# A change to a kernel

A Trainium2 kernel in raw Bass. Each change is traced through the code before it is run; then its result is given, and at the end why.

## The inputs

From the reference program:

~~~python
kernel_name = 'mk_adaln_d1_jaxref_r4_93bb07'
~~~

The reference program's inputs, by name, type and shape:

~~~text
L0_attn_x: float32 [4, 1024, 256]
L0_attn_Wq: float32 [256, 256]
L0_attn_Wk: float32 [256, 256]
L0_attn_Wv: float32 [256, 256]
L0_attn_Wo: float32 [256, 256]
L0_ffn_gate_w: float32 [16, 256]
L0_ffn_w_gate: float32 [16, 256, 128]
L0_ffn_w_up: float32 [16, 256, 128]
L0_ffn_w_down: float32 [16, 128, 256]
L0_ffn_ws_gate: float32 [256, 128]
L0_ffn_ws_up: float32 [256, 128]
L0_ffn_ws_down: float32 [128, 256]
L0_c: float32 [4, 256]
L0_wmod: float32 [256, 1536]
~~~

## The kernel

This version passes the check below. Parts that the changes do not touch are left out, as marked.

~~~python
from contextlib import ExitStack
import concourse.bass as bass
from concourse import mybir
ALU = mybir.AluOpType
ACT = mybir.ActivationFunctionType
AX = mybir.AxisListType
F32 = mybir.dt.float32
BF16 = mybir.dt.bfloat16
I32 = mybir.dt.int32
U32 = mybir.dt.uint32
ds = bass.ds
SP, PE = mybir.EngineType.SP, mybir.EngineType.PE
P = 128
MASKED = -1e30
EPS = 1e-5
SATURATED = 16.6355
UNROLL = 4
def bass_adaln_attention_moe(nc, x, wq, wk, wv, wo, gate_w, w_gate, w_up, w_down, ws_gate, ws_up,
                             ws_down, cond, w_mod, out):
    B, T, D = x.shape
# ... lines 21 to 28 left out
    TPB = T // P
    TILES = B * TPB
    GROUP = 4
# ... lines 32 to 57 left out
    with ExitStack() as ctx:
        def sb(name, shape, dt=F32):
            return ctx.enter_context(nc.sbuf_tensor(name, shape, dt))
# ... lines 61 to 77 left out
        minus_half = sb("minus_half", [P, 8])
# ... lines 79 to 92 left out
        w_route = sb("w_route", [P, C, NR])
        wsd_sb = sb("wsd_sb", [P, D])
        wsd_gated = sb("wsd_gated", [P, D])
        w_gu = sb("w_gu", [P, NE * C * 2 * M])
        w_dn = sb("w_dn", [P, NE * D])
        w_now = sb("w_now", [P, 2, C, 2 * M])
        cond_in = sb("cond_in", [B, D])
        cond_act = sb("cond_act", [B, D])
        cond_t = sb("cond_t", [P, C, B])
        wmod_sb = sb("wmod_sb", [P, C, 6 * D])
        wmod_flat = wmod_sb[:].rearrange("p c n -> p (c n)")
        kt_bd = wmod_flat[:, 0:H * P].rearrange("p (c i n) -> p c i n", c=C, i=CH)
        mod_col = sb("mod_col", [P, 2 * C * B])
        GA, SB_, CB, GB = range(4)
        def normed(b, n):
            last = TPB - 2 if b == 0 else TPB - 1
            return (slice(0, 2), slice(2, last), slice(TPB - 1, TPB), slice(last, TPB - 1))[n]
        def norm_of(b, j):
            return 0 if j < 2 else 2 if j == TPB - 1 else 3 if b == 0 and j == TPB - 2 else 1
        norms = ["a0", "00", "10", "a1", "30", "01", "20", "11"]
        for b in range(1, B):
            norms += [f"a{b + 1}", f"0{b + 1}", f"2{b}", f"1{b + 1}"] if b + 1 < B else [f"2{b}"]
        def scale_no(b, j):
# ... lines 116 to 121 stand in the diff
        sm_stats = sb("sm_stats", [2 * NB, 6])
        sm_mv = sb("sm_mv", [2 * NB, 2])
        sm_rstd = sb("sm_rstd", [2 * NB, 2])
        sm_h = sb("sm_h", [P, C, 2, B, SINKS])
        sm_q_t = sb("sm_q_t", [P, C, NB])
        sink_kt = sb("sink_kt", [P, C, CH, NB])
        sink_v = sb("sink_v", [H * SINKS, B * H * DA])
        sm_m = sb("sm_m", [NB, H])
        sm_p = sb("sm_p", [NB, B, H, SINKS])
        sm_pt = sb("sm_pt", [H * SINKS, B, NB])
        sm_r = sb("sm_r", [NB, H])
        sm_o = sb("sm_o", [NB, H, DH])
        sm_ot = sb("sm_ot", [P, C, NB])
        sm_ga = sb("sm_ga", [NB, D])
        at_stats = sb("at_stats", [P, 6])
        at_mv = sb("at_mv", [P, 2])
        at_rs = sb("at_rs", [P, 2])
        at_xn_sb = sb("at_xn_sb", [P, D])
        at_ht = sb("at_ht", [P, C, P])
        qt = sb("qt", [P, C, P])
        v_aug = sb("v_aug", [P, H, DA])
        m_sink = sb("m_sink", [P, H])
        m_win = sb("m_win", [P, H])
        less_sink = sb("less_sink", [P, H])
        less_max = sb("less_max", [P, H])
        p_sink = sb("p_sink", [P, H, SINKS])
        p_win = sb("p_win", [P, H, P])
        p_flat = p_win[:].rearrange("p h n -> p (h n)")
        mod = p_flat[0:B, 0:6 * D]
        pt_sink = sb("pt_sink", [H * SINKS, P])
        pt_win = sb("pt_win", [P, H, P])
        rden = sb("rden", [P, H])
        o_n = sb("o_n", [P, H, DH])
        o_t = sb("o_t", [P, C, P])
        o_g = sb("o_g", [P, D])
        sm_q = o_n[:].rearrange("p h s -> p (h s)")[0:NB, :]
        sm_x1 = o_g[0:NB, :]
        st = sb("st", [P, TPB, 6])
        mv = sb("mv", [P, TPB, 2])
# ... lines 161 to 166 stand in the diff
        sg = sb("sg", [P, UNROLL, M])
        act_sb = sb("act_sb", [P, UNROLL, M])
        act_t = sb("act_t", [P, UNROLL, P])
        logit = sb("logit", [P, TPB, NE])
        top_v = sb("top_v", [P, TPB, 8])
        top_i = sb("top_i", [P, TPB, 8], U32)
        top_if = sb("top_if", [P, GROUP, TOPK])
        hot = sb("hot", [P, TOPK, GROUP, NE])
        mask_b = sb("mask_b", [P, GROUP, NE], BF16)
        mask_sum = sb("mask_sum", [P, NE])
        counted_b = sb("counted_b", [P, HALVES + 1, NE], BF16)
        place = sb("place", [P, GROUP, NE])
        at_place = sb("at_place", [P, TOPK, GROUP, NE])
        slot_f = sb("slot_f", [P, TOPK, GROUP])
        slot_i = sb("slot_i", [P, TOPK, TPB], I32)
        val_all = sb("val_all", [P, TOPK, TILES])
        e_neg = sb("e_neg", [P, TOPK * TILES])
        score = sb("score", [P, TOPK, TILES])
        total = sb("total", [P, TILES])
        w_tok = sb("w_tok", [P, TOPK * TILES])
        tile_no = sb("tile_no", [P, 1])
        ones_row = sb("ones_row", [P, SEG])
        seg_step = sb("seg_step", [P, SEG])
# ... lines 190 to 222 left out
        got_mem = [h_flat[:, n * 1024:(n + 1) * 1024] for n in range(2)]
        got_mem += [wmod_flat[:, n * 1024:(n + 1) * 1024] for n in range(3)] + [pt_flat[:, 1024:2048]]
        RING = len(got_mem)
        got_mem = [got_mem[p % RING] for p in range(AHEAD)]
        got_mem += [w_gu[:, n * 1024:(n + 1) * 1024] for n in range(PAIRS - AHEAD)]
        got_pair = [m.rearrange("p (t n d) -> p t n d", t=PAIR, n=TOPK) for m in got_mem]
        LAG = 2 * UNROLL
        def half_loaded(h):
            started = lambda h: (h + 1) * PER_HALF + NE
            return started(h) if h >= FULL_BY else min(started(h) + EARLY, started(FULL_BY))
        def weigh_at(t):
            d, odd = divmod(t - half_loaded(0) - LAG - 2, 2)
            return d if d >= 0 and not odd and d < TILES else None
        KEEP = half_loaded(0) + 2 * LAG + UNROLL
        def first_bank(d):
            return bank[4] if d < HEAD else bank[d % 2]
        HEAD = sum(weigh_at(t) is not None for t in range(SURE))
        names = """
        ld_cond ld_wmod ld_small ld_wqk ld_wv ld_ws ld_exp pad_dmas
        const setup_ps cond_ready mod_rows mod_ready ld_wmod_rows ld_last
        col_ready mod_out mod_first mod_in sm_gate_sb
        sm_veps sm_rs sm_xnr sm_chain sm_hr sm_kqr sm_vr sm_ps sm_sub sm_exp sm_ptr
# ... lines 245 to 251 stand in the diff
        """.split()
        S = {n: sem(n) for n in names}
        COND_T, MOD_COLS, SMALL_T, MOD_GA_SB, MOD_CB_GB, SMALL_QK, SMALL_V, SMALL_GATE = range(1, 9)
        ld_x = [sem(f"ld_x{b}") for b in range(B)]
        (xt_in, ex_tr_ps, ex_ht, ex_gu_ps, ex_silu, ex_act_sb, ex_w, ex_y_ps, ex_y_sb, row_ready,
         y_out) = [
            [sem(f"{n}{k}") for k in range(UNROLL)] for n in """
            xt_in ex_tr_ps ex_ht ex_gu_ps ex_silu ex_act_sb ex_w ex_y_ps ex_y_sb row_ready
            y_out""".split()]
        scattered = [sem(f"scattered{j}") for j in range(0, TPB, 2)]
        got_in = [sem(f"got_in{r}") for r in range(RING)]
        got_late = sem("got_late")
        def got_sem(p):
            if p < AHEAD:
                return got_in[p % RING], 16 * PAIR * (p // RING + 1)
            if p == AHEAD:
                return got_late, 16 * PAIR
            return ld_x[p - AHEAD - 1], 32 + 16 * PAIR
        def got(d, n):
            return got_pair[d // PAIR][:, d % PAIR, n, :]
        def xcols(t):
            return xs[:, ds(t * D, D)]
# ... lines 274 to 293 left out
        def pad_experts(eng, engine, first):
            rows = nc.values_load_multi_w_load_instructions(
                misc[0:1, first:first + NE // 2], (engine,), min_val=0, max_val=ROWS - P,
                skip_runtime_bounds_check_because="a count of at most all tokens, on its expert's first row")[1]
            for j, row in enumerate(rows):
                eng.dma_start(slots[ds(row, P), :], pad_rows(first + j)).then_inc(S["pad_dmas"], 16)
# ... lines 300 to 304 left out
        def table(engine, first, n, top):
            return nc.values_load_multi_w_load_instructions(
                tab[0:1, ds(first, n)], (engine,), min_val=0, max_val=top,
# ... lines 308 to 310 left out
        def _(sp):
# ... lines 312 to 315 left out
            sp.dma_start(xcols(TPB - 1), x[0, T - P:T, :]).then_inc(S["ld_last"], 16)
# ... lines 317 to 321 left out
            def load_x(b):
                tiles = TPB - 1 if b == 0 else TPB
                sp.dma_start(xs[:, b * TPB * D:(b * TPB + tiles) * D].rearrange("p (j d) -> p j d", d=D),
                             x[b, 0:tiles * P, :].rearrange("(j p) d -> p j d", p=P)).then_inc(ld_x[b], 16)
# ... lines 326 to 331 left out
            sp.dma_start(mod_rows_out, mod[:, 2 * D:6 * D]).then_inc(S["mod_out"], 16)
# ... lines 333 to 339 left out
            for b in range(B):
                sp.wait_ge(ld_x[b], 16)
                j = b * TPB + TPB - 2
                sp.dma_start(xs[P - SINKS:P, j * D:(j + 1) * D],
                             sm_x1[b * SINKS:(b + 1) * SINKS, :]).then_inc(ld_x[b], 16)
            gu = w_gu[:].rearrange("p (c e m) -> p e c m", c=C, m=2 * M)
            for n, w in enumerate((w_gate, w_up)):
                for c in range(C):
                    sp.wait_ge(S["h_ready"], TPB + 2 + 3 * (n * C + c))
                    sp.dma_start(gu[:, :, c, n * M:(n + 1) * M],
                                 w[:, c * P:(c + 1) * P, :].rearrange("e p m -> p e m")).then_inc(S["ld_exp"], 16)
            sp.wait_ge(S["h_ready"], TPB + 2 + 3 * 2 * C)
# ... lines 352 to 432 left out
        def _(pool):
            c = Chain(pool, S["const"])
            c.done(pool.memset(ident[:], 0.0))
            c.done(pool.affine_select(out=ident[:], in_=ident[:], pattern=[[-1, P]], compare_op=ALU.not_equal,
                                        fill=1.0, base=0, channel_multiplier=1))
            c.done(pool.memset(minus_half[:], -0.5))
            c.done(pool.memset(head_block[:], 1.0))
            c.done(pool.affine_select(out=head_block[:], in_=head_block[:], pattern=[[-SINKS, H]],
                                      compare_op=ALU.is_ge, fill=0.0, base=0, channel_multiplier=1))
            c.done(pool.affine_select(out=head_block[:], in_=head_block[:], pattern=[[SINKS, H]],
                                      compare_op=ALU.is_ge, fill=0.0, base=SINKS - 1, channel_multiplier=-1))
            c.done(pool.memset(own_rows[:], 1.0))
            c.done(pool.affine_select(out=own_rows[:], in_=own_rows[:], pattern=[[-DH, CH]],
                                      compare_op=ALU.is_ge, fill=0.0, base=0, channel_multiplier=1))
            c.done(pool.affine_select(out=own_rows[:], in_=own_rows[:], pattern=[[DH, CH]],
                                      compare_op=ALU.is_ge, fill=0.0, base=DH - 1, channel_multiplier=-1))
            c.done(pool.tensor_copy(ident_b[:], ident[:]))
            c.done(pool.memset(causal_b[:], 0.0))
            c.done(pool.affine_select(out=causal_b[:], in_=causal_b[:], pattern=[[-1, P]], compare_op=ALU.is_ge,
                                      fill=MASKED, base=0, channel_multiplier=1))
            c.done(pool.memset(pick_rows[:], 0.0))
            c.done(pool.affine_select(out=pick_rows[:], in_=pick_rows[:], pattern=[[-1, B], [0, SINKS]],
                                      compare_op=ALU.not_equal, fill=1.0, base=0, channel_multiplier=1))
            c.done(pool.memset(v_aug[:], 1.0))
            pool.wait_ge(S["sm_veps"], 1)
# ... lines 458 to 464 stand in the diff
            c.done(pool.memset(small_mask_b[:], 0.0))
            c.done(pool.affine_select(out=small_mask_b[:], in_=small_mask_b[:],
                                      pattern=[[-SINKS, B], [0, H], [-1, SINKS]], compare_op=ALU.is_ge,
                                      fill=MASKED, base=0, channel_multiplier=1))
            c.done(pool.affine_select(out=small_mask_b[:], in_=small_mask_b[:],
                                      pattern=[[SINKS, B], [0, H], [0, SINKS]], compare_op=ALU.is_ge,
                                      fill=MASKED, base=SINKS - 1, channel_multiplier=-1))
            c.done(pool.memset(before_b[:], 0.0))
            c.done(pool.affine_select(out=before_b[:], in_=before_b[:], pattern=[[-1, P]], compare_op=ALU.is_ge,
                                      fill=1.0, base=0, channel_multiplier=1))
            c.done(pool.memset(ones_b[:], 1.0))
            c.done(pool.memset(counted_b[:], 0.0))
            c.done(pool.memset(pads[:, 0:D], 0.0))
            c.done(pool.memset(pads[:, D:], -1.0))
            c.done(pool.iota(token2[:], pattern=[[2 * P, TILES]], base=0, channel_multiplier=2,
                             allow_small_or_imprecise_dtypes=True))
            c.done(pool.iota(pads[:, D::2], pattern=[[P, NPAD]], base=TOPK * B * T - 1, channel_multiplier=1,
                             allow_small_or_imprecise_dtypes=True))
            c.done(pool.memset(ones_row[:], 1.0))
            c.done(pool.iota(expert_no[:], pattern=[[1, NE]], base=0, channel_multiplier=0,
                             allow_small_or_imprecise_dtypes=True))
            c.done(pool.iota(expert_row[:], pattern=[[CAP * P, NE]], base=0, channel_multiplier=0,
                             allow_small_or_imprecise_dtypes=True))
            c.done(pool.iota(tile_no[:], pattern=[[0, 1]], base=0, channel_multiplier=1,
                             allow_small_or_imprecise_dtypes=True))
            c.done(pool.memset(seg_step[:], 1.0))
            c.done(pool.memset(seg_step[:, NE - 1:SEG - 1:NE], 1.0 - NE))
# ... lines 492 to 499 stand in the diff
                        out=slots, out_offset=bass.IndirectOffsetOnAxis(ap=slot_i[:, k, j:j + 1], axis=0),
                        in_=h_sb[:, j, :], in_offset=None).then_inc(scattered[j // 2], 16)
            def scale(b, j):
                pool.wait_ge(S["x_centred"], scale_no(b, j) + 1)
                pool.tensor_tensor(scaled[:, j, :], scaled[:, j, :], mbc(b, CB), ALU.mult).then_inc(S["x_scaled"], 1)
            rsqrt(0, 0)
            pool.wait_ge(S["ld_ws"], 48)
            pool.wait_ge(S["mod_first"], 16)
            scale(0, 0)
            scale(0, 1)
            for b in range(B):
                rsqrt(b, 1)
                scale(b, 2)
                scale(b, 3)
                if b > 0:
                    pool.wait_ge(S["slots_ready"], b * GPB)
                    scatter(GROUP)
                scale(b, 4)
                if b > 0:
                    scatter(GROUP + 1)
                    pool.wait_ge(S["y_ps"], b * TPB)
                pool.tensor_tensor(wsd_gated[:], wsd_sb[:], mbc(b, GB), ALU.mult).then_inc(S["wsd_ready"], 1)
                if b > 0:
                    scatter(GROUP + 2)
                scale(b, 5)
# ... lines 525 to 530 left out
                scale(b, 6)
# ... lines 532 to 537 left out
                if b + 1 < B:
                    if b == 0:
                        pool.wait_ge(S["mod_in"], 16 * (B - 1))
                    scale(b + 1, 0)
                    scale(b + 1, 1)
# ... lines 543 to 551 left out
            def add_out(d):
                pool.wait_ge(S["gated_ready"], d + 1)
                pool.tensor_tensor(xcols(d), xcols(d), got(d, 0), ALU.add).then_inc(S["out_ready"], 1)
# ... lines 555 to 572 left out
        def _(act):
            copy = lambda o, i: act.activation(o, i, ACT.Copy)
# ... lines 575 to 582 left out
            act.activation(silu_first[:], minus_half[0:1, 0:1], ACT.Exp)
            for n, done in ((1, MOD_GA_SB), (2, MOD_CB_GB)):
                act.wait_ge(S["setup_ps"], done)
                copy(mod[:, n * 2 * D:(n + 1) * 2 * D], bank[4 + n][0:B, :]).then_inc(S["mod_rows"], 1)
# ... lines 587 to 592 left out
            def tanh(b, j):
                act.wait_ge(S["gu_ps"], b * TPB + j)
                act.activation(sg[:, (j - 1) % UNROLL, :], bank[1][:, NE:NE + M], ACT.Tanh, scale=0.5)\
                    .then_inc(S["tanh_ready"], 1)
            def act_copy(b, j):
                act.wait_ge(S["aps_ready"], b * TPB + j - 1)
                copy(act_t[:, (j - 2) % UNROLL, :], bank[2][:, 0:P]).then_inc(S["act_t_sb"], 1)
            def h_copy(b, j):
                act.wait_ge(S["tr_ps"], b * TPB + j + 1)
                copy(ht[:, j % UNROLL, :, :].rearrange("p c n -> p (c n)"), bank[0][:, 0:D]).then_inc(S["tr_sb"], 1)
            def at_exp(b, g):
                act.wait_ge(S["at_sub"], b * (HG + 1) + g + 1)
                if g == HG:
                    act.activation(p_sink[:], p_sink[:], ACT.Exp).then_inc(S["at_exp"], 1)
                    return
                for i in range(4):
                    h = 4 * g + i
                    last = act.activation(p_win[:, h, :], bank[4 + g % 2][:, i * P:(i + 1) * P], ACT.Exp, scale=SCALE,
                                          bias=less_max[:, h:h + 1])
                last.then_inc(S["at_exp"], 1)
            def at_probs(b, g):
                act.wait_ge(S["at_pt"], b * (HG + 1) + g + 1)
                if g < HG:
                    copy(pt_win[:, 4 * g:4 * g + 4, :].rearrange("p h n -> p (h n)"), bank[PT_BANK[g]][:])\
# ... lines 617 to 624 stand in the diff
                    .then_inc(S["x_centred"], 1)
            def second_keys(b, heads):
                for i in heads:
                    last = act.activation(kt_bd[:, 1, i, :], bank[4][:, 2 * P:3 * P], ACT.Copy,
                                          scale=own_rows[:, i:i + 1])
                if i == CH - 1:
                    last.then_inc(S["at_qs"], 1)
            def queries(b):
                act.wait_ge(S["at_q"], b + 1)
                copy(qt[:].rearrange("p c n -> p (c n)"), bank[4][:, 0:D]).then_inc(S["at_qs"], 1)
            def own_values(b):
                act.wait_ge(S["at_v"], b + 1)
# ... lines 637 to 648 stand in the diff
            act.activation(sm_p[:], sm_p[:], ACT.Exp, scale=SCALE).then_inc(S["sm_exp"], 1)
            for b in range(B):
                if b > 0:
                    tanh(b, 0)
                    queries(b)
                    second_keys(b, range(0, 3))
                    act_copy(b, 0)
                h_copy(b, 0)
                if b == 0:
                    small_probs()
                else:
                    second_keys(b, range(3, CH))
# ... lines 661 to 666 stand in the diff
                h_copy(b, 1)
                at_exp(b, 0)
                centre(b, 4)
                tanh(b, 2)
                at_probs(b, 0)
                act_copy(b, 2)
                h_copy(b, 2)
                if b == 0:
                    small_out_t()
                at_exp(b, 1)
                at_exp(b, 2)
                centre(b, 5)
                tanh(b, 3)
                at_probs(b, 1)
                act_copy(b, 3)
                h_copy(b, 3)
                at_exp(b, 3)
                at_exp(b, 4)
                if b > 0:
                    centre(b, 6)
                at_probs(b, 2)
                tanh(b, 4)
                at_probs(b, 3)
                at_probs(b, 4)
# ... lines 691 to 711 stand in the diff
            def ex_h(k, n):
                act.wait_ge(ex_tr_ps[k], n)
                copy(ht[:, k, :, :].rearrange("p c n -> p (c n)"), bank[k % 2][:, 0:D]).then_inc(ex_ht[k], 1)
            def ex_y(k, n, stored):
                act.wait_ge(ex_y_ps[k], n)
                if stored is not None:
                    act.wait_ge(y_out[k], stored * 16)
                copy(y_sb[:, k, :], bank[6 + k % 2][:, 0:D]).then_inc(ex_y_sb[k], 1)
            def ex_s(k, n):
                act.wait_ge(ex_gu_ps[k], n)
                act.activation(sg[:, k, :], bank[2 + k % 2][:, 0:P], ACT.Silu).then_inc(ex_silu[k], 1)
            def weigh(d):
                act.wait_ge(*got_sem(d // PAIR))
                if d > 0:
                    act.wait_ge(S["both_ready"], d if d < HEAD else d - 1)
                act.activation(first_bank(d)[:, 0:D], got(d, 0), ACT.Copy, scale=w_tok[:, d:d + 1])\
                    .then_inc(S["part_ready"], 1)
            ex_h(0, 1)
            act.wait_ge(S["tables"], 1)
            act.activation(e_neg[:], val_all[:].rearrange("p k t -> p (k t)"), ACT.Exp, scale=-1.0)\
                .then_inc(S["e_ready"], 1)
            act.activation(silu_first[:], ones_row[0:1, 0:1], ACT.Silu)
            for t in range(SURE):
# ... lines 735 to 759 left out
        def _(pe):
# ... lines 761 to 829 left out
            mm(bank[1][0:NB, 0:D], pick_rows[:], mod[:, 2 * D:3 * D], start=True, stop=True)\
# ... lines 831 to 914 left out
            def tr(b, j):
                pe.wait_ge(S["h_ready"], b * TPB + j + 1)
# ... lines 917 to 919 left out
            def gate_up(b, j, first=False):
                pe.wait_ge(S["tr_sb"], b * TPB + j)
                if not first or j >= 2:
# ... lines 923 to 928 left out
            def act_tr(b, j, first=False):
                pe.wait_ge(S["act_ready"], b * TPB + j - 1)
                if not first or j >= 3:
                    pe.wait_ge(S["act_t_sb"], b * TPB + j - 2)
                transpose(bank[2][:, 0:P], act_sb[:, (j - 2) % UNROLL, :]).then_inc(S["aps_ready"], 1)
            def down(b, j, first=False, part=None):
# ... lines 935 to 937 left out
                if j == 3:
                    pe.wait_ge(S["wsd_ready"], b + 1)
                if not first or j >= 4:
# ... lines 941 to 1103 left out
        def _(dve):
# ... lines 1105 to 1107 left out
            def at_norm(b, at):
                at.done(v.bn_stats(at_stats[:], xcols(b * TPB + TPB - 1)), alone=True)
                at.done(v.bn_aggr(at_mv[:], at_stats[:]))
                v.tensor_scalar(at_rs[:, 0:1], at_mv[:, 1:2], EPS, None, ALU.add).then_inc(S["ln_veps"], 1)
            def at_xn(b):
                dve.wait_ge(S["ln_rstd"], norm_no(b, "a"))
                v.tensor_scalar(at_xn_sb[:], xcols(b * TPB + TPB - 1), at_mv[:, 0:1], at_rs[:, 1:2], ALU.subtract,
# ... lines 1115 to 1135 left out
            def at_sinks_less_max(b):
                wait_apart(dve, S["at_sub"], b * (HG + 1) + HG)
                v.scalar_tensor_tensor(p_sink[:], ls, SCALE, less_max[:].unsqueeze(2).to_broadcast([P, H, SINKS]),
                                       ALU.mult, ALU.add)\
                    .then_inc(S["at_sub"], 1)
            def at_normalise(b, at):
                dve.wait_ge(S["at_o"], b + 1)
                ob = bank[7][:, 0:H * DA].rearrange("q (h s) -> q h s", h=H)
                at.done(v.reciprocal(rden[:], ob[:, :, DH]))
                v.tensor_tensor(o_n[:], ob[:, :, 0:DH], rden[:].unsqueeze(2).to_broadcast([P, H, DH]), ALU.mult)\
                    .then_inc(S["at_on"], 1)
            def at_add(b, at):
                dve.wait_ge(S["at_out"], b + 1)
                at.done(v.tensor_tensor(o_g[:], bank[5][:, 0:D], mbc(b, GA), ALU.mult))
                tail = xcols(b * TPB + TPB - 1)
                v.tensor_tensor(tail, tail, o_g[:], ALU.add).then_inc(S["at_x"], 1)
            def norm_stats(b, n, ln):
                r = range(TPB)[normed(b, n)]
                for j in r:
                    v.bn_stats(st[:, j, :], xcols(b * TPB + j)).then_inc(S["ln_ch"], 1)
                    ln.n += 1
                dve.wait_ge(S["ln_ch"], ln.n)
                for j in r:
# ... lines 1159 to 1169 stand in the diff
                if j == TPB - 1:
                    v.scalar_tensor_tensor(centred[:, 0, :], xcols(b * TPB + j), mv[:, j, 0:1], mbc(b, CB),
                                           ALU.subtract, ALU.mult).then_inc(S["h_cent"], 1)
                if not first:
                    dve.wait_ge(scattered[j // 2], b * (2 * 16 * TOPK))
                if j == TPB - 1:
                    wait_apart(dve, S["h_cent"], b + 1)
                else:
                    dve.wait_ge(S["x_scaled"], scale_no(b, j) + 1)
                v.scalar_tensor_tensor(h_sb[:, j, 0:D], scaled[:, j, :] if j < TPB - 1 else centred[:, 0, :],
                                       rstd[:, j:j + 1], mbc(b, SB_), ALU.mult, ALU.add).then_inc(S["h_ready"], 1)
            def activation(b, j):
                k = (j - 1) % TPB
                dve.wait_ge(S["tanh_ready"], b * TPB + j)
                v.scalar_tensor_tensor(act_sb[:, k % UNROLL, :], sg[:, k % UNROLL, :], 1.0, bank[1][:, NE + M:NR],
                                       ALU.add, ALU.mult).then_inc(S["act_ch"], 1)
                v.tensor_scalar(logit[:, k, :], bank[1][:, 0:NE], SATURATED, None, ALU.min)\
                    .then_inc(S["lg_ready"], 1)
                wait_apart(dve, S["act_ch"], b * TPB + j)
                v.scalar_tensor_tensor(act_sb[:, k % UNROLL, :], bank[1][:, NE:NE + M], 0.5,
                                       act_sb[:, k % UNROLL, :], ALU.mult, ALU.mult).then_inc(S["act_ready"], 1)
                wait_apart(dve, S["lg_ready"], b * TPB + j)
                v.max(top_v[:, k, :], logit[:, k, :]).then_inc(S["top_ch"], 1)
                wait_apart(dve, S["top_ch"], b * (2 * TPB) + 2 * j - 1)
                v.max_index(top_i[:, k, :], top_v[:, k, :], logit[:, k, :]).then_inc(S["top_ch"], 1)
            def add_y(b, j):
                dve.wait_ge(S["y_ps"], b * TPB + j - 2)
                x = xcols(b * TPB + j - 3)
                v.tensor_tensor(x, x, bank[3][:, 0:D], ALU.add).then_inc(S["y_added"], 1)
            rt = Chain(dve, S["rt_ch"])
            def chosen(half, lo=0, hi=GROUP):
                b, g = divmod(half, GPB)
                n, part = hi - lo, part_no(half, lo)
                first = half * GROUP + lo
# ... lines 1204 to 1212 left out
                for col, src in ((D, token2[:, ds(first, n)]), (D + 1, top_if[:, lo:hi, 0])):
                    v.tensor_copy(h_sb[:, r, col], src).then_inc(S["rt_ch"], 1)
                    rt.n += 1
                v.tensor_copy(val_all[:, :, ds(first, n)], top_v[:, r, 0:TOPK].rearrange("p t k -> p k t"))\
# ... lines 1217 to 1243 left out
            at, ln = Chain(dve, S["at_ch"]), Chain(dve, S["ln_ch"])
            ch.done(v.bn_stats(sm_stats[:], sm_in))
            ch.done(v.bn_aggr(sm_mv[:], sm_stats[:]))
            v.tensor_scalar(sm_rstd[:, 0:1], sm_mv[:, 1:2], EPS, None, ALU.add).then_inc(S["sm_veps"], 1)
# ... lines 1248 to 1257 left out
            dve.wait_ge(S["col_ready"], 2)
            dve.wait_ge(S["setup_ps"], SMALL_T)
            def by_batch(cols):
                return cols.unsqueeze(1).unsqueeze(3).to_broadcast([P, 2, B, SINKS])
            for k in range(C):
                v.tensor_tensor(sm_h[:, k, :, :, :],
                                bank[0][:, k * 2 * NB:(k + 1) * 2 * NB].rearrange("p (n b i) -> p n b i", n=2, b=B),
                                by_batch(mod_col[:, (C + k) * B:(C + k + 1) * B]), ALU.mult).then_inc(S["sm_hr"], 1)
            dve.wait_ge(S["sm_hr"], C)
            for k in range(C):
                v.tensor_tensor(sm_h[:, k, :, :, :], sm_h[:, k, :, :, :], by_batch(mod_col[:, k * B:(k + 1) * B]), ALU.add)\
                    .then_inc(S["sm_hr"], 1)
            at_modulate(0)
            dve.wait_ge(S["sm_hr"], 2 * C)
            for k in range(C):
                rep = sm_hrep[:, k * B * H * SINKS:(k + 1) * B * H * SINKS]
                v.tensor_copy(rep.rearrange("p (b h i) -> p b h i", b=B, h=H),
                              sm_h[:, k, 0, :, :].unsqueeze(2).to_broadcast([P, B, H, SINKS]))\
                    .then_inc(S["sm_hr"], 1)
            dve.wait_ge(S["mod_rows"], 2)
            g = Chain(dve, S["mod_rows"], at=2)
            gates = mod.rearrange("b (s d) -> b s d", d=D)[:, 2::3, :]
            g.done(v.scalar_tensor_tensor(gabs, gates, -1.0, gates, ALU.mult, ALU.max))
# ... lines 1281 to 1290 stand in the diff
                .then_inc(S["col_ready"], 1)
            v.tensor_copy(sm_q_t[:].rearrange("p c q -> p (c q)"), bank[1][:, C * NB:2 * C * NB])\
                .then_inc(S["sm_kqr"], 1)
            for c in range(C):
                v.tensor_tensor(sink_kt[:, c, :, :],
                                bank[1][:, c * NB:(c + 1) * NB].unsqueeze(1).to_broadcast([P, CH, NB]),
                                own_rows[:].unsqueeze(2).to_broadcast([P, CH, NB]), ALU.mult)\
                    .then_inc(S["sm_kqr"], 1)
            at_keys(0)
            dve.wait_ge(S["setup_ps"], SMALL_V)
            sv = sink_v[:].rearrange("p (b h s) -> p b h s", b=B, h=H)
            for b in range(B):
                src = bank[2 + b // 2][0:H * SINKS, (b % 2) * D:(b % 2 + 1) * D]
                v.tensor_tensor(sv[:, b, :, 0:DH], src.rearrange("p (h s) -> p h s", h=H),
                                head_block[:].unsqueeze(2).to_broadcast([H * SINKS, H, DH]), ALU.mult)\
                    .then_inc(S["sm_vr"], 1)
            v.tensor_copy(sv[:, :, :, DH], head_block[:].unsqueeze(1).to_broadcast([H * SINKS, B, H]))\
                .then_inc(S["sm_vr"], 1)
            dve.wait_ge(S["sm_ps"], 1)
            lg = bank[0][0:NB, 0:B * H * SINKS].rearrange("q (b h k) -> q b h k", b=B, h=H)
            ch.done(v.tensor_reduce(sm_m[:], lg.rearrange("q b h k -> q h b k"), AX.XY, ALU.max))
            v.tensor_tensor(sm_p[:], lg, sm_m[:].unsqueeze(1).unsqueeze(3).to_broadcast([NB, B, H, SINKS]), ALU.subtract)\
                .then_inc(S["sm_sub"], 1)
# ... lines 1314 to 1327 left out
            def early_table(step):
                if step == 0:
# ... lines 1330 to 1336 left out
                    tb.done(v.tensor_scalar(full_end[:, 1:], full_c, float(EARLY), None, ALU.min))
                    tb.done(v.tensor_tensor(seg_k[:, 0:NE], full_end[:, 1:], full_end[:, 0:NE], ALU.subtract))
                else:
# ... lines 1340 to 1351 left out
                    tb.done(v.scalar_tensor_tensor(full_sum[0:1, 1], full_sum[0:1, 0], float(CAP), full_sum[0:1, 1], ALU.mult,
                                                   ALU.add))
                    v.tensor_scalar(tab[:, TABLE:TABLE + EARLY], full_sum[0:1, 1], float(P), None, ALU.mult)\
                        .then_inc(S["early_ready"], 1)
            def expert_table(step):
# ... lines 1357 to 1366 left out
                elif step == 1:
                    tb.done(v.tensor_tensor(seg_n, seg_k[:, NE:], seg_k[:, 0:SEG], ALU.subtract))
                    tb.done(v.tensor_tensor_scan(seg_end, ones_row[:], seg_n, float(EARLY), ALU.mult, ALU.add))
# ... lines 1370 to 1386 left out
                elif step == 4:
# ... lines 1388 to 1392 left out
                    tb.done(v.scalar_tensor_tensor(seg_n[0:1, EARLY:TABLE], tile_e[0:1, EARLY:], float(CAP),
                                                   bank[4][0:1, P + EARLY:P + TABLE], ALU.mult, ALU.add))
                    v.tensor_scalar(tab[:, TABLE + EARLY:2 * TABLE], seg_n[0:1, EARLY:TABLE], float(P), None, ALU.mult)\
                        .then_inc(S["tables"], 1)
                elif step == 5:
                    tb.done(v.tensor_scalar(n_fours[:, 0:1], seg_end[0:1, SEG - 1:], 1.0 / UNROLL, -2.5 / UNROLL, ALU.mult,
                                            ALU.add))
                    tb.done(v.tensor_scalar(n_fours[:, 1:2], n_fours[:, 0:1], ROUND, None, ALU.add))
                    v.tensor_scalar(misc[:, NE:NE + 1], n_fours[:, 1:2], -ROUND, float(SURE // UNROLL), ALU.add, ALU.max)\
                        .then_inc(S["tables"], 1)
            DVEE = mybir.EngineType.DVE
            def ex_weights(k, e, n):
                if n is not None:
                    dve.wait_ge(ex_gu_ps[(k - 2) % UNROLL], n)
                v.tensor_copy(w_now[:, k % 2, :, :], w_gu[:].rearrange("p (c n) -> p c n", c=C)[:, :, ds(e, 2 * M)])\
                    .then_inc(ex_w[k], 1)
            for b in range(B):
                first = b == 0
                if b == 1:
                    dve.wait_ge(S["mod_in"], 16 * (B - 1))
                h_tile(b, 0, first)
                if not first:
                    add_y(b - 1, 7)
                    activation(b, 0)
                if not first:
                    at_keys(b)
                    chosen(b * GPB - 1)
# ... lines 1420 to 1427 stand in the diff
                if not first:
                    dve.wait_ge(S["y_ps"], b * TPB - 1)
                    ranked(b * GPB - 1)
                h_tile(b, 2, first)
                if first:
                    small_normalise()
                else:
                    placed(b * GPB - 1)
                    add_y(b, 1)
                at_less_max(b, 1, at)
                activation(b, 2)
                at_less_max(b, 2, at)
                h_tile(b, 3, first)
                if not first:
                    add_y(b, 2)
                at_less_max(b, 3, at)
                activation(b, 3)
                at_sinks_less_max(b)
                if first:
                    small_add()
                h_tile(b, 4, first)
                add_y(b, 3)
                if first:
                    dve.wait_ge(ld_x[1], 16)
                if b + 1 < B:
                    at_norm(b + 1, at)
                activation(b, 4)
                chosen(b * GPB)
                add_y(b, 4)
                h_tile(b, 5, first)
# ... lines 1458 to 1468 stand in the diff
                activation(b, 5)
                h_tile(b, 6, first)
                if b == B - 1:
                    early_table(1)
                at_add(b, at)
                if b + 1 < B:
                    at_xn(b + 1)
                dve.wait_ge(S["at_x"], b + 1)
                norm_stats(b, 2, ln)
                add_y(b, 5)
                activation(b, 6)
                h_tile(b, 7, first)
                add_y(b, 6)
                if b == B - 1:
                    dve.wait_ge(S["ld_exp"], 16 * (2 * C + 1))
                    dve.wait_ge(S["early_ready"], 1)
                    e = table(DVEE, 0, UNROLL, (NE - 1) * 2 * M)
                    ex_weights(0, e[0], None)
                    ex_weights(1, e[1], None)
# ... lines 1488 to 1495 stand in the diff
            ranked(HALVES - 1, 0, PART)
            placed(HALVES - 1, 0, PART)
            add_y(B, 0)
            chosen(HALVES - 1, PART, GROUP)
            ranked(HALVES - 1, PART, GROUP)
            placed(HALVES - 1, PART, GROUP)
            def token_weights():
                dve.wait_ge(S["e_ready"], 1)
                sc = score[:].rearrange("p k t -> p (k t)")
                tb.done(v.tensor_scalar(e_neg[:], e_neg[:], 1.0, None, ALU.add))
                tb.done(v.reciprocal(sc, e_neg[:]))
                tb.done(v.tensor_tensor(total[:], score[:, 0, :], score[:, 1, :], ALU.add))
                tb.done(v.tensor_scalar(total[:], total[:], 1e-20, None, ALU.add))
                tb.done(v.reciprocal(total[:], total[:]))
                for n in range(TOPK):
                    tb.done(v.scalar_tensor_tensor(w_tok[:, n * TILES:(n + 1) * TILES], score[:, n, :], ROUTE_SCALE,
                                                  total[:], ALU.mult, ALU.mult))
            def ex_act(k, n):
                dve.wait_ge(ex_silu[k], n)
                v.tensor_tensor(act_t[:, k, :], bank[2 + k % 2][:, P:2 * P], sg[:, k, :], ALU.mult)\
                    .then_inc(ex_act_sb[k], 1)
            def rows(t, col, k, n):
                dve.wait_ge(xt_in[k], xt_loads(t) if isinstance(t, int) else n * 16)
# ... lines 1519 to 1594 left out
~~~

## The check

Each version is built for the chip and then run in the instruction-level simulator with its race detector on. The run must end, and the outputs must be finite and agree with the reference within bounds. A version can fail by a data race, a semaphore race, a deadlock, NaN or inf, wrong values, a read of memory that it has not written, or a refusal by the build. The simulator fills memory that was never written with NaN and refuses most reads of bytes that still belong to an earlier tile.

## Change 1, to the kernel above

~~~diff
--- before.py
+++ after.py
@@ -116,6 +116,9 @@
             return b * (TPB - 1) + j
         def norm_no(b, n):
             return norms.index(f"{n}{b}") + 1
+        by_dve = [n for n in norms if n[0] in "a2"]
+        def veps_no(b, n):
+            return by_dve.index(f"{n}{b}") + 1
         PT_BANK = 6, 6, 4, 6, 5
         mod_bc = sb("mod_bc", [P, B * 4 * D])
         xs = sb("xs", [P, TILES * D])
@@ -161,6 +164,8 @@
         veps = sb("veps", [P, TPB])
         rstd = sb("rstd", [P, TPB])
         less_mean = sb("less_mean", [P, TPB])
+        square_sum = sb("square_sum", [P, TPB])
+        unread = sb("unread", [P, D])
         scaled = sb("scaled", [P, TPB - 1, D])
         centred = sb("centred", [P, 2, D])
         sm_hrep = centred[:].rearrange("p a d -> p (a d)")
@@ -245,7 +250,7 @@
         sm_or sm_otr sm_done
         at_ch at_xn at_xnt at_h at_q at_k at_v at_qs at_ks at_vs at_log at_sub
         at_exp at_pt at_pts at_o at_on at_ot at_ots at_out at_x
-        ln_ch ln_veps ln_rstd x_centred x_scaled h_cent h_ready wsd_ready
+        ln_ch ln_veps ln_rstd x_mean x_var x_centred x_scaled h_cent h_ready wsd_ready
         tr_ps tr_sb gu_ps tanh_ready act_ch act_ready aps_ready act_t_sb y_ps y_added lg_ready top_ch rt_ch masks rank_ps
         rank_read slots_ready
         early_ready cnt_ps seg_ready seg_ps tb tables waited_apart e_ready part_ready both_ready gated_ready out_ready saved
@@ -458,7 +463,7 @@
             pool.tensor_tensor(sm_rstd[:, 1:2], sm_rstd[:, 0:1], minus_half[0:2 * NB, 0:1], ALU.pow)\
                 .then_inc(S["sm_rs"], 1)
             def last_norm(b):
-                pool.wait_ge(S["ln_veps"], norm_no(b, "a"))
+                pool.wait_ge(S["ln_veps"], veps_no(b, "a"))
                 pool.tensor_tensor(at_rs[:, 1:2], at_rs[:, 0:1], minus_half[:, 0:1], ALU.pow)\
                     .then_inc(S["ln_rstd"], 1)
             last_norm(0)
@@ -492,8 +497,13 @@
             assert c.n == N_CONST
             def rsqrt(b, n):
                 r = normed(b, n)
-                pool.wait_ge(S["ln_veps"], norm_no(b, n))
-                pool.tensor_tensor(rstd[:, r], veps[:, r], minus_half[:, r], ALU.pow).then_inc(S["ln_rstd"], 1)
+                if n == 2:
+                    pool.wait_ge(S["ln_veps"], veps_no(b, n))
+                    pool.tensor_tensor(rstd[:, r], veps[:, r], minus_half[:, r], ALU.pow).then_inc(S["ln_rstd"], 1)
+                else:
+                    pool.wait_ge(S["x_var"], scale_no(b, r.stop))
+                    pool.tensor_scalar(rstd[:, r], square_sum[:, r], D * EPS, -0.5, ALU.add, ALU.pow)\
+                        .then_inc(S["ln_rstd"], 1)
             def scatter(j):
                 for k in range(TOPK):
                     pool.indirect_dma_start(
@@ -617,8 +627,17 @@
                         .then_inc(S["at_pts"], 1)
                 else:
                     copy(pt_sink[:], bank[PT_BANK[g]][0:H * SINKS, 0:P]).then_inc(S["at_pts"], 1)
+            def statistics(b, j):
+                if j in (0, TPB - 2):
+                    act.wait_ge(ld_x[b], 16 if j == 0 else 32)
+                act.activation(unread[:], xcols(b * TPB + j), ACT.Copy, scale=-1.0 / D, accum_out=less_mean[:, j:j + 1])\
+                    .then_inc(S["x_mean"], 1)
+                if b > 0:
+                    act.wait_ge(S["ln_rstd"], norm_no(b - 1, norm_of(b - 1, j)))
+                act.wait_ge(S["x_mean"], scale_no(b, j) + 1)
+                act.activation(unread[:], xcols(b * TPB + j), ACT.Square, bias=less_mean[:, j:j + 1],
+                               accum_out=square_sum[:, j:j + 1]).then_inc(S["x_var"], 1)
             def centre(b, j):
-                act.wait_ge(S["ln_veps"], norm_no(b, norm_of(b, j)))
                 if b > 0:
                     act.wait_ge(S["h_ready"], (b - 1) * TPB + j + 1)
                 act.activation(scaled[:, j, :], xcols(b * TPB + j), ACT.Identity, bias=less_mean[:, j:j + 1])\
@@ -637,12 +656,15 @@
                 copy(v_aug[:, :, 0:DH], bank[6][:, 0:D].rearrange("p (h s) -> p h s", s=DH))\
                     .then_inc(S["at_vs"], 1)
             act.wait_ge(S["const"], N_CONST)
+            statistics(0, 0)
+            statistics(0, 1)
             queries(0)
             second_keys(0, range(CH))
             own_values(0)
-            act.wait_ge(ld_x[0], 16)
             centre(0, 0)
             centre(0, 1)
+            statistics(0, 2)
+            statistics(0, 3)
             act.wait_ge(S["setup_ps"], SMALL_GATE)
             copy(sm_ga[:], bank[1][0:NB, 0:D]).then_inc(S["sm_gate_sb"], 1)
             act.wait_ge(S["sm_sub"], 1)
@@ -661,6 +683,9 @@
                     own_values(b)
                 centre(b, 2)
                 centre(b, 3)
+                if b == 0:
+                    statistics(b, 4)
+                    statistics(b, 5)
                 tanh(b, 1)
                 if b > 0:
                     act_copy(b, 1)
@@ -691,21 +716,32 @@
                 act_copy(b, 4)
                 h_copy(b, 4)
                 if b == 0:
+                    statistics(b, 6)
                     centre(b, 6)
                 tanh(b, 5)
                 act.wait_ge(S["at_ot"], b + 1)
                 copy(o_t[:].rearrange("p c n -> p (c n)"), bank[6][:, 0:D]).then_inc(S["at_ots"], 1)
                 if b + 1 < B:
+                    statistics(b + 1, 0)
                     centre(b + 1, 0)
+                    statistics(b + 1, 1)
                     centre(b + 1, 1)
                 act_copy(b, 5)
                 h_copy(b, 5)
+                if b + 1 < B:
+                    statistics(b + 1, 2)
+                    statistics(b + 1, 3)
                 tanh(b, 6)
                 act_copy(b, 6)
                 h_copy(b, 6)
+                if b + 1 < B:
+                    statistics(b + 1, 4)
+                    statistics(b + 1, 5)
                 tanh(b, 7)
                 act_copy(b, 7)
                 h_copy(b, 7)
+                if b + 1 < B:
+                    statistics(b + 1, 6)
             tanh(B, 0)
             act_copy(B, 0)
             act_copy(B, 1)
@@ -1159,11 +1195,7 @@
                     v.bn_aggr(mv[:, j, :], st[:, j, :]).then_inc(S["ln_ch"], 1)
                     ln.n += 1
                 dve.wait_ge(S["ln_ch"], ln.n)
-                if n != 2:
-                    v.tensor_scalar(less_mean[:, normed(b, n)], mv[:, normed(b, n), 0], -1.0, None, ALU.mult)\
-                        .then_inc(S["ln_ch"], 1)
-                    ln.n += 1
-                v.tensor_scalar(veps[:, normed(b, n)], mv[:, normed(b, n), 1], EPS, None, ALU.add)\
+                v.tensor_scalar(veps[:, normed(b, n)], mv[:, normed(b, n), 1], EPS, float(D), ALU.add, ALU.mult)\
                     .then_inc(S["ln_veps"], 1)
             def h_tile(b, j, first):
                 dve.wait_ge(S["ln_rstd"], norm_no(b, norm_of(b, j)))
@@ -1281,10 +1313,8 @@
             g.done(v.tensor_scalar(gsign, gates, 0.0, 2.0, ALU.is_ge, ALU.mult))
             g.done(v.tensor_scalar(gabs, gabs, 0.25, None, ALU.max))
             g.done(v.scalar_tensor_tensor(gates, gsign, -1.0, gabs, ALU.add, ALU.mult))
-            v.tensor_scalar(mod[:, 4 * D:5 * D], mod[:, 4 * D:5 * D], 1.0, None, ALU.add)\
+            v.tensor_scalar(mod[:, 4 * D:5 * D], mod[:, 4 * D:5 * D], 1.0, D ** 0.5, ALU.add, ALU.mult)\
                 .then_inc(S["mod_ready"], 1)
-            dve.wait_ge(ld_x[0], 16)
-            norm_stats(0, 0, ln)
             dve.wait_ge(S["setup_ps"], SMALL_QK)
             dve.wait_ge(S["const"], N_CONST)
             v.tensor_copy(w_route[:, :, 0:NE], bank[1][:, C * 2 * NB:C * 2 * NB + C * NE].rearrange("p (c e) -> p c e", c=C))\
@@ -1420,8 +1450,6 @@
                 h_tile(b, 1, first)
                 if not first:
                     add_y(b, 0)
-                if first:
-                    norm_stats(b, 1, ln)
                 at_sink_max(b, at)
                 activation(b, 1)
                 at_less_max(b, 0, at)
@@ -1458,11 +1486,8 @@
                 if first:
                     for small in ld_x:
                         dve.wait_ge(small, 32)
-                    norm_stats(b, 3, ln)
                 ranked(b * GPB)
                 placed(b * GPB)
-                if b + 1 < B:
-                    norm_stats(b + 1, 0, ln)
                 at_normalise(b, at)
                 if b == B - 1:
                     early_table(0)
@@ -1488,8 +1513,6 @@
                 if b + 1 < B:
                     at_modulate(b + 1)
                 activation(b, 7)
-                if b + 1 < B:
-                    norm_stats(b + 1, 1, ln)
             add_y(B - 1, 7)
             chosen(HALVES - 1, 0, PART)
             activation(B, 0)
~~~

### Trace

1. Diff in order.
 - Names: `by_dve` and `veps_no` number only the "a" and "2" norms.
 - Buffers: `square_sum` [P,TPB], `unread` [P,D]. Semaphores: `x_mean`, `x_var`.
 - Pool: `last_norm` waits on `veps_no`; `rsqrt` keeps the pow path for n=2, otherwise waits `x_var` and raises `square_sum + D*EPS` to -0.5.
 - ACT: `statistics` is new, `centre` loses its `ln_veps` wait, the early `ld_x[0]` wait moves into `statistics`, and calls are placed through the loop.
 - DVE: `norm_stats` drops `less_mean` and scales veps by D; mod columns 4D:5D gain a factor sqrt(D); the calls with n = 0, 1, 3 go, with the `ld_x[0]` wait.

2. Do the `ln_veps` numbers match? With B = 4 taken as an example, `norms` is a0 00 10 a1 30 01 20 11 a2 02 21 12 a3 03 22 13 23, so `by_dve` is a0 a1 20 a2 21 a3 22 23. DVE issues at_norm(1) before norm_stats(0,2), then a2, 21, a3, 22, 23. The counts agree. `ln_rstd` is still counted by `norms`; Pool's order of those calls has not changed.

3. Do the `x_var` targets match? `scale_no(b,j)` is 7b+j with TPB = 8. ACT calls (0,0..6), then (1,0..6), in order, so `x_var` is 7b+j+1 after tile j. rsqrt(0,0) waits 2, rsqrt(0,1) with slice 2:6 waits 6, rsqrt(0,3) with 6:7 waits 7, rsqrt(1,0) waits 9, rsqrt(1,1) with 2:7 waits 14. Each covers exactly the columns read. `x_mean` has one incrementer and target 7b+j+1.

4. Arithmetic: Copy with scale -1/D, summed, gives -mean. Square with that bias sums (x-mean)^2. The rsqrt result is 1/sqrt(D(var+eps)), too small by sqrt(D). Column block 4D:5D of `mod` is index 2 after 2D, which is CB, now times sqrt(D). Tile 7 uses `centred` times CB and a veps scaled by `float(D)`, so it matches. `gates` takes blocks 2 and 5 and the visible matmul reads 2D:3D; `at_rs` is untouched. The values agree.

5. Read-after-write on ACT: the Square reads `less_mean` after `act.wait_ge(S["x_mean"], scale_no(b, j) + 1)`. Every `centre(b,j)` follows its `statistics(b,j)`: (0,4) and (0,5) come before centre(0,4); (1,2..6) at the end of pass 0 precede centre(1,2). The removed `ln_veps` wait therefore loses nothing for this operand.

6. Does input data arrive first? Tile 0 waits `ld_x[b]` 16 and tiles 1 to 5 follow on the same queue. Tile 6 waits 32, after SP's small rows land. SP issues that second DMA only after 16, so 32 is unambiguous. DVE no longer waits `ld_x[0]` early, but its first write to a batch-0 tile, `add_y`, follows y_ps, hence h_tile, x_scaled, x_centred and the ACT wait. at_norm(1) keeps its own `ld_x[1]` wait; the loop of 32-waits remains for later batches.

7. `square_sum` reuse: ACT's Square(1,2) overwrites a column that Pool read in rsqrt(0,1). It is preceded by `act.wait_ge(S["ln_rstd"], norm_no(b - 1, norm_of(b - 1, j)))`, count 3. For j=6 of batch 0 the norm is "30", count 5. Ordered.

8. `rstd` reuse: previously DVE's own increment put Pool's rewrite after h_tile. Now rsqrt(1,0) waits `x_var` 9. ACT reaches that only past h_copy(0,4), which waits tr_ps 5, which PE issues after h_ready 5; tiles 0 and 1 have been read. rsqrt(1,1) waits 14, after h_copy(0,7) and so after h_ready 8. rsqrt(0,3) writes a fresh column. No race here.

9. `scaled` reuse: centre still waits `h_ready` for b > 0. `less_mean[:, j]` is rewritten by Copy(b+1,j) after centre(b,j) read it, both on ACT, which the Trainium skill describes as strict FIFO. Between (0,6)'s centre and (1,6)'s Copy lie many awaited ACT results.

10. Is the write-after-write on `unread` a race? Square(0,0) is followed directly by Copy(0,1) into the same bytes with no wait on `x_var`. Both are ACT instructions in one FIFO, neither value is read, and equal-length streams write in the same order. The hazard measured for a ScalarE accumulator is a stale read, and that read has its wait. Whether the detector objects to unordered writes of one queue is not stated by the Trainium skill; this stays the open risk.

11. Deadlock at start: statistics(0,0) now comes before queries(0), so `ld_x[0]` must not depend on queries(0). The SP lines between are partly left out. In the old code DVE took `ld_x[0]` before at_keys(0) and the small values, so the load did not need that later DVE work; no printed line ties it to queries(0).

12. Deadlock in the loop: rsqrt(0,1) needs statistics(0,5), which ACT issues after h_copy(0,0), small_probs and centre(0,3); h_tile(0,0) needs only "00". rsqrt(1,0) now waits for ACT past `at_ot` 1. If it sat before scale(0,6), could `at_ot` need h_tile(0,6)? tr(0,6) reuses bank 0, drained by h_copy(0,5), which ACT issues after the `at_ot` wait, so PE cannot need tr(0,6) before at_ot. at_normalise(0) precedes h_tile(0,6) on DVE. No cycle appears. rsqrt(1,1) needs statistics(1,6) after h_copy(0,7), whose h_tile(0,7) needs "20", issued earlier by Pool. Its Square waits "30", done.

13. DVE chain: norm_stats(b,2) adds one bn_stats and one bn_aggr, `ln.n` goes 1 then 2, and the removed increment left with its count. veps column 7 is rewritten after DVE waited the previous "2" in h_tile. Dropping the middle calls leaves no other wait behind.

14. Operands: Square, Copy and Identity write fp32 SBUF; the [P,1] bias and accumulator share all partitions. Pool's tensor_scalar takes SBUF and two immediates, with a pow that Pool already runs as tensor_tensor. Growth is D*4 + 32 bytes, 1 KiB if D is 256; the total cannot be formed from the printed lines. Two more semaphores bring the visible count to 154; the core has 256, of which some are reserved.

15. Weighing: every buffer crossing engines has a closing wait, the numbering agrees, and the sqrt(D) factors cancel. The riskiest new access is the rewriting of `unread` by consecutive ACT instructions; ACT's strict FIFO closes it, and the dependent read is closed by the `x_mean` wait. Next come the hidden SP lines and Pool's pow form. The forecast is that the version should pass.

Verdict before the run: it passes the check (chance of passing: 70 in 100).

### Result

The version was refused by the build.

~~~text
AssertionError: tensor_scalar on nc.gpsimd: op0=add and op1=pow must each be one of bypass, add, subtract, mult, max, min, is_equal, is_gt, is_ge, is_le, is_lt, the Pool engine's TENSOR_SCALAR op set (neuron-cc: NCC_IXCG966 "Instruction engine check failed (Pool)"; a bit-vector op pair is a Vector-engine-only form there, NCC_IBIR766). not_equal and the bit-vector ops run on nc.vector.tensor_scalar; divide, pow, mod and abs_max on neither engine's tensor_scalar
  line 1614, in kernel: bass_adaln_attention_moe(nc, *args)
  line 437, in bass_adaln_attention_moe: @block.gpsimd
  line 515, in _: rsqrt(0, 0)
  line 505, in rsqrt: pool.tensor_scalar(rstd[:, r], square_sum[:, r], D * EPS, -0.5, ALU.add, ALU.pow)\
~~~

## Trying a fix

The message refuses `pool.tensor_scalar(rstd[:, r], square_sum[:, r], D * EPS, -0.5, ALU.add, ALU.pow)` in `rsqrt`, first reached at `rsqrt(0, 0)`. Its `op0=add` is in the Pool set it lists; `op1=pow` is not, and `pow` is allowed on neither engine's `tensor_scalar`. Change 1 brought in this fused form for every n except 2. The n = 2 path and `last_norm` still raise through `pool.tensor_tensor` with `minus_half`, a form that the kernel before the change built and passed with. A repair has to keep the sum from ACT, add `D * EPS` with an allowed operator, and raise it through that older form. The second instruction reads what the first wrote, so a completion wait has to stand between them. Adding in place on Pool keeps the existing `x_var` and `ln_rstd` ordering. No other printed Pool call has `pow` in a `tensor_scalar`.

~~~diff
--- before.py
+++ after.py
@@ -251,5 +251,5 @@
         at_ch at_xn at_xnt at_h at_q at_k at_v at_qs at_ks at_vs at_log at_sub
         at_exp at_pt at_pts at_o at_on at_ot at_ots at_out at_x
-        ln_ch ln_veps ln_rstd x_mean x_var x_centred x_scaled h_cent h_ready wsd_ready
+        ln_ch ln_veps ln_rstd x_mean x_var x_eps x_centred x_scaled h_cent h_ready wsd_ready
         tr_ps tr_sb gu_ps tanh_ready act_ch act_ready aps_ready act_t_sb y_ps y_added lg_ready top_ch rt_ch masks rank_ps
         rank_read slots_ready
@@ -496,4 +496,5 @@
             c.done(pool.memset(seg_step[:, NE - 1:SEG - 1:NE], 1.0 - NE))
             assert c.n == N_CONST
+            sums = Chain(pool, S["x_eps"])
             def rsqrt(b, n):
                 r = normed(b, n)
@@ -503,5 +504,6 @@
                 else:
                     pool.wait_ge(S["x_var"], scale_no(b, r.stop))
-                    pool.tensor_scalar(rstd[:, r], square_sum[:, r], D * EPS, -0.5, ALU.add, ALU.pow)\
+                    sums.done(pool.tensor_scalar(square_sum[:, r], square_sum[:, r], D * EPS, None, ALU.add))
+                    pool.tensor_tensor(rstd[:, r], square_sum[:, r], minus_half[:, r], ALU.pow)\
                         .then_inc(S["ln_rstd"], 1)
             def scatter(j):
~~~

Both Pool operators are now in forms the build should take, and `sums.done` orders the add before the power as the constant chain does. ACT's next Square on a column waits for `ln_rstd`, which follows both, so the in-place write is covered. One semaphore is added and no SBUF. The refusal came before the ACT block was built, so a fault there may be hidden: successive writes of `unread` without a wait are the main doubt. Chance of passing: 66 in 100.

The patched version failed with a data race.

~~~text
RaceCondition: Single-core race (core 0)
WRITE(unread) without proper synchronization with prior op WRITE(unread) which is Activation instruction #10, but this WRITE is only synchronized with Activation instructions through #9.
Prior Instruction I-1917 : ACT Activation wait:S[x_mean]>=1 out=[dt.float32@unread_set:[[256, 128], [1, 256]], dt.float32@square_sum_set:[[8, 128], [1, 1]]] in=[dt.float32@xs_set:[[8192, 128], [1, 256]], dt.float32@less_mean_set:[[8, 128], [1, 1]], 1, 0] func=ActivationFunctionType.Square  update:S[x_var]++1
Current Instruction I-1918 : ACT Activation out=[dt.float32@unread_set:[[256, 128], [1, 256]], dt.float32@less_mean_set+1:[[8, 128], [1, 1]]] in=[dt.float32@xs_set+256:[[8192, 128], [1, 256]], 0, -0.00390625, 0] func=ActivationFunctionType.Copy  update:S[x_mean]++1
~~~

### A second try, on top of the first

The build's refusal is gone, so the first cause and patch held; it hid a second fault of change 1. The prior write is the Square of `statistics(0, 0)`: it writes `unread`, waited `x_mean` for 1 and raises `x_var`. The current one is the Copy of `statistics(0, 1)`, with input `xs_set+256`, output `less_mean_set+1` and no wait. Before it the ACT stream had only waited for the Copy of tile 0, hence "through #9", while the Square is #10. Queue order alone does not close this write after write. The inner pair, Copy then Square, is already closed by `x_mean`. Every call after the first has the same gap, so the mend belongs in `statistics`: before the Copy, `x_var` must have reached `scale_no(b, j)`, the number of Squares before it, as ACT takes the tiles in that numbering.

~~~diff
--- before.py
+++ after.py
@@ -633,4 +633,6 @@
                 if j in (0, TPB - 2):
                     act.wait_ge(ld_x[b], 16 if j == 0 else 32)
+                if scale_no(b, j) > 0:
+                    act.wait_ge(S["x_var"], scale_no(b, j))
                 act.activation(unread[:], xcols(b * TPB + j), ACT.Copy, scale=-1.0 / D, accum_out=less_mean[:, j:j + 1])\
                     .then_inc(S["x_mean"], 1)
~~~

Each Copy now follows the completed Square before it, and each Square its own Copy, so all writes of `unread` are ordered. The wait is on earlier ACT work only, so it adds no cycle, and it orders later `x_var` increments after the ones that Pool counts. For tile (0, 0) the count is 0 and the wait is skipped. What remains is a race further on, among left-out lines or in the reuse of `rstd`, or a deadlock around `at_ot`. Chance of passing: 77 in 100.

The patched version passed the check.

The check passed with both patches in, so the Pool pair and the `x_var` wait cure the two faults for the check; the patched version was not run on a chip. "Every call after the first has the same gap" is false: before `statistics(0, 6)`, `h_copy(0, 4)` already implies `x_var` 6. The same holds before `statistics(b + 1, 0)` for b > 0: `h_copy(b, 4)` comes after `rsqrt(b, 1)`, which waits `x_var` for 7b + 7. In these calls the wait repeats known order; back-to-back calls, such as (0, 0) and (0, 1), need it. The body of `Chain` stands in left-out lines, so that `sums.done` waits for the add before the power is inferred from its use and from the passing run.

## Why change 1 failed

The rule that decides the refusal comes from the message: an op pair is legal only if the Pool engine's tensor_scalar takes both ops. Before the change the two halves were apart: the Vector engine added the epsilon, and Pool took the -0.5 from the tensor `minus_half`, in a tensor_tensor.

The race was a second fault, which the refusal had hidden. For the check, two ACT writes to the same bytes are ordered only if the second comes after a wait that implies that the first has completed, or after an explicit drain between them; their place in one queue does not supply that. That nothing reads `unread` changes the output values not at all, but it is no exemption from the check. Before the change neither the buffer nor the accumulating activations existed: the statistics came from `bn_stats` on the Vector engine, with a separate column block of `st` for each tile of a batch.

On a chip. The build refuses this version, so no program exists and nothing reaches a chip.

The trace in hindsight. Step 14 went wrong: "Pool's tensor_scalar takes SBUF and two immediates, with a pow that Pool already runs as tensor_tensor". It carried an op's legality from one instruction form to another without checking. The printed code held a hint. Every other Pool pow shown (`sm_rstd`, `at_rs`, `rstd`) is a tensor_tensor against `minus_half`, and no printed tensor_scalar other than the new one carries `ALU.pow`. The hint called for doubt; the op set itself had to be known.

Step 10 found the pair of `unread` writes that the later run reported, and rightly left it open. Step 15 then overreached: it said that strict FIFO closes the pair. Queue order does not by itself mean that one instruction has finished before the next begins: the Trainium skill's page "ScalarE: Activation LUTs" has back-to-back ACTIVATEs overlapping by about 93 ns. The run on the first patch showed that the race detector objects, and the patched version passed once each Copy waited for the Squares before it.

The recounts of steps 2 and 3 hold.

To carry over. When a change fuses two operations into one Pool tensor_scalar, check both ops against the set allowed for that instruction on that engine; a pow accepted in tensor_tensor does not make it legal there. When it also adds a scratch output that nothing reads, look for a completion wait between successive writes of it, on one engine too.
